# A change to a kernel

A Trainium2 kernel in raw Bass. Each change is traced through the code before it is run; then its result is given, and at the end why.

## The inputs

From the reference program:

~~~python
kernel_name = 'mk_decoder_postln_d2_seqx_r8_714a7e'
~~~

The reference program's inputs, by name, type and shape:

~~~text
x: float32 [8, 128, 256]
ctx_2048: float32 [8, 128, 256]
fside_S2_0: float32 [128]
L0_attn_w_qkv: float32 [256, 6144]
L0_attn_w_o: float32 [2048, 256]
L0_xattn_ssm_kernel: float32 [16, 256]
L0_xattn_D: float32 [16]
L0_ffn_gate: float32 [256, 32]
L0_ffn_gate_up_proj: float32 [32, 256, 192]
L0_ffn_down_proj: float32 [32, 96, 256]
L1_attn_wq: float32 [256, 256]
L1_attn_wk: float32 [64, 256]
L1_attn_wv: float32 [64, 256]
L1_attn_wo: float32 [256, 256]
L1_xattn_k: float32 [16, 256]
L1_ffn_Wg: float32 [704, 256]
L1_ffn_Wu: float32 [704, 256]
L1_ffn_Wd: float32 [256, 704]
L1_ffn_Wr: float32 [8, 256]
L1_ffn_Ag: float32 [8, 16, 256]
L1_ffn_Bg: float32 [8, 704, 16]
L1_ffn_Au: float32 [8, 16, 256]
L1_ffn_Bu: float32 [8, 704, 16]
L1_ffn_Ad: float32 [8, 16, 704]
L1_ffn_Bd: float32 [8, 256, 16]
~~~

## The kernel

This version passes the check below. Parts that the changes do not touch are left out, as marked.

~~~python
from contextlib import ExitStack
import concourse.bass as bass
from concourse import mybir
F32 = mybir.dt.float32
F32R = mybir.dt.float32r
BF16 = mybir.dt.bfloat16
U32 = mybir.dt.uint32
ALU = mybir.AluOpType
ACT = mybir.ActivationFunctionType
AX = mybir.AxisListType.X
P = 128
B, S, D = 8, 128, 256
DK = D // P
TOK = B * S
HALF = TOK // 2
EPS = 1e-5
NH, DH = 16, 128
CH, CI = 16, 8
NE0, TOP0, INTER = 32, 4, 96
NB0 = NE0 * INTER // P
NQ, NKV, HD = 32, 8, 8
REP = NQ // NKV
DFF, NE1, TOP1, RANK = 704, 8, 2, 16
FB = (DFF + P - 1) // P
# ... lines 25 to 27 left out
SHARED = ARENA - 4 * TOK - P
A_WO = 3 * DK * P
C_DOWN = 2 * DK * P
F_BASE = 2 * DK * P
# ... lines 32 to 37 stand in the diff
Q_W, Q_WS, K_W, K_WS, V_W, O_W = 0, D, 2 * D, 3 * D, 4 * D, 4 * D + NKV * HD
Q_COLS = O_W + D
C_ID, C_COS, C_SIN, C_CAUSAL, C_HQ = 0, P, 2 * P, 3 * P, 4 * P
# ... lines 41 to 46 stand in the diff
    eng.sem_inc(sem, 1)
def two_at_a_time(eng, n, body):
    body(0, 0)
    body(1, 1)
    with eng.Fori(1, n // 2 - 1) as i:
        body(2 * i, 0)
        body(2 * i + 1, 1)
    body(n - 2, 0)
    body(n - 1, 1)
def decoder_layers(nc, x_nat, x_t, ctx_t, w_attn0, wo_attn0, toep0, skip0, w_res, w_moe, w_down0, sel3, w_attn1, toep1, bias1,
                   w_ffn1, w_low, sel_low, w_bd, consts, out):
    with ExitStack() as ctx:
        def sb(name, shape, dt=F32):
            return ctx.enter_context(nc.sbuf_tensor(name, shape, dt))
        def sem(name):
            return ctx.enter_context(nc.semaphore(name))
        bank = ctx.enter_context(nc.psum_tensor("bank", [P, 8, 512], F32))
        xN = sb("xN", [P, B, D])
        rN = sb("rN", [P, B, D])
        xT = sb("xT", [P, DK, TOK])
        xTh = sb("xTh", [P, DK, TOK], F32R)
        xTl = sb("xTl", [P, DK, TOK], F32R)
        cst = sb("cst", [P, CONST_COLS])
        wres = sb("wres", [P, DK, R_COLS])
# ... lines 71 to 77 stand in the diff
        st = sb("st", [P, B, 6])
        mv = sb("mv", [P, B, 2])
        ve = sb("ve", [P, B])
        sd = sb("sd", [P, B])
        rstd = sb("rstd", [P, B])
        nmean = sb("nmean", [P, B // 2])
        shift = sb("shift", [P, B // 2])
# ... lines 85 to 91 stand in the diff
        top8 = sb("top8", [P, B, 8])
        idx8 = sb("idx8", [P, B, 8], U32)
        idxf = sb("idxf", [P, B, 8])
        we1 = sb("we1", [P, B, NE1])
# ... lines 96 to 109 stand in the diff
            sb_first("arena_start", [P, SHARED], F32)
            ones = sb_first("ones", [P, P])
            Eh = sb_first("Eh", [P, TOK])
# ... lines 113 to 116 left out
        cT = sb("cT", [P, DK, B, S])
# ... lines 118 to 120 left out
        def take(cols, fresh=False):
# ... lines 122 to 186 left out
        bd_in = sem("bd_in")
# ... lines 188 to 191 left out
        w_split = sem("w_split")
# ... lines 193 to 215 left out
        ln_var = sem("ln_var")
        ln_sd = sem("ln_sd")
        ln_scale = sem("ln_scale")
        ln_x0 = sem("ln_x0")
        ln_x1 = sem("ln_x1")
# ... lines 221 to 282 left out
        stack_act = sem("stack_act")
        stack_dve = sem("stack_dve")
        sel_low_in = sem("sel_low_in")
        sel_low_done = sem("sel_low_done")
        low_hi = sem("low_hi")
        low_split = sem("low_split")
        gate1_done = sem("gate1_done")
# ... lines 290 to 296 stand in the diff
        wrep_done = sem("wrep_done")
        wt_psum = sem("wt_psum")
        wt_evac = sem("wt_evac")
        dw_done = sem("dw_done")
        bd_done = sem("bd_done")
        dve_chain = sem("dve_chain")
        out_done = sem("out_done")
        hi_done = sem("hi_done")
        hi_first = sem("hi_first")
# ... lines 306 to 311 stand in the diff
        outring_in = [sem("outring_in0"), sem("outring_in1")]
        block = ctx.enter_context(nc.Block())
        @block.sync
        def _(sp):
            sp.dma_start(xT[:], x_t.rearrange("(k p) t -> p k t", p=P)).then_inc(xt_in, 16)
            def load_attn0(h, slot):
                sp.wait_ge(w_split, count(h - 1))
                settle(sp, sp_settled)
                sp.dma_start(ring[:, slot, 0:A_WO], w_attn0[h, :, :]).then_inc(ring_in[slot], 16)
                sp.wait_ge(wo_split, count(h - 1))
                settle(sp, sp_settled)
                sp.dma_start(outring[:, slot, :], wo_attn0[h, :, :]).then_inc(outring_in[slot], 16)
            load_attn0(0, 0)
            load_attn0(1, 1)
            sp.dma_start(xN[:], x_nat).then_inc(x_in, 16)
            sp.dma_start(cst[:], consts).then_inc(const_in, 16)
# ... lines 328 to 334 stand in the diff
                load_attn0(2 * i, 0)
                load_attn0(2 * i + 1, 1)
            def load_toep(src, layer, h, slot):
                sp.wait_ge(conv_done, count(2 * (CH * layer + h - 3)))
                settle(sp, sp_settled)
                flat = src[h, :, :]
                sp.dma_start(toep[:, slot, :], flat).then_inc(toep_in[slot], 16)
            def load_moe(n, slot):
                sp.wait_ge(w_split, NH + n - 1)
                settle(sp, sp_settled)
                sp.dma_start(ring[:, slot, 0:C_DOWN], w_moe[n, :, :]).then_inc(ring_in[slot], 16)
                sp.wait_ge(wo_split, NH + n - 1)
# ... lines 347 to 361 stand in the diff
            load_moe(0, 0)
            load_moe(1, 1)
            with sp.Fori(1, CH // 4) as i:
# ... lines 365 to 370 left out
            with sp.Fori(1, NB0 // 2) as i:
                load_moe(2 * i, 0)
                load_moe(2 * i + 1, 1)
            load_ffn1(0, 0)
            load_ffn1(1, 1)
            sp.dma_start(lowraw[:, 1, :], sel_low).then_inc(sel_low_in, 16)
            load_low(0, 0)
            with sp.Fori(1, CH // 4) as i:
                for slot in range(4):
# ... lines 380 to 391 stand in the diff
            sp.wait_ge(out_done, 32)
        @block.gpsimd
        def _(pool):
            def split_attn0(h, slot):
                pool.wait_ge(ring_in[slot], 8 * (h - slot) + 16)
                pool.wait_ge(proj_done, count(6 * (h - 1)))
                settle(pool, pool_settled)
                if isinstance(h, int) and h == 0:
                    pool.wait_ge(hi_first, 1)
                else:
                    pool.tensor_copy(ringh[:, slot, :], ring[:, slot, 0:A_WO]).then_inc(hi_done, 1)
                    pool.wait_ge(hi_done, h)
                pool.tensor_tensor(ringl[:, slot, :], ring[:, slot, 0:A_WO], ringh[:, slot, :].bitcast(F32),
                                   ALU.subtract).then_inc(w_split, 1)
# ... lines 406 to 410 left out
            def split_moe(n, slot):
                pool.wait_ge(ring_in[slot], 8 * (NH + n - slot) + 16)
                if isinstance(n, int) and n < 2:
                    pool.wait_ge(proj_done, 6 * NH)
                else:
                    pool.wait_ge(u_done, count(2 * (n - 1)))
                settle(pool, pool_settled)
                pool.tensor_copy(ringh[:, slot, 0:C_DOWN], ring[:, slot, 0:C_DOWN]).then_inc(hi_done, 1)
                pool.wait_ge(hi_done, NH + n)
                pool.tensor_tensor(ringl[:, slot, 0:C_DOWN], ring[:, slot, 0:C_DOWN],
                                   ringh[:, slot, 0:C_DOWN].bitcast(F32), ALU.subtract).then_inc(w_split, 1)
            def conv_products(layer, h, slot, left, right):
                pool.wait_ge(conv_done, count(2 * (CH * layer + h - 1)))
                for m in range(DK):
# ... lines 425 to 427 left out
                    pool.tensor_tensor(o, a, c, ALU.mult).then_inc(kv_done, 1)
# ... lines 429 to 445 left out
            pool.wait_ge(down_done, 2 * NB0)
# ... lines 447 to 460 left out
            def spread(b, slot):
                pool.wait_ge(scores1_done, count(NKV * (b - 1)))
# ... lines 463 to 471 left out
                for r in range(2):
# ... lines 473 to 475 left out
                    pool.tensor_tensor(kel[slot][:, r, :, :], k1, hq, ALU.mult).then_inc(ke_ready, 1)
# ... lines 477 to 495 left out
            with pool.Fori(1, CH // 2) as i:
# ... lines 497 to 499 left out
            for m in range(DK):
                sk = skr[:, m, :].unsqueeze(2).broadcast_to([P, B * CH, CI])
                ins = pool.tensor_tensor(bx1[:, m, :, :].rearrange("p b (h j) -> p (b h) j", j=CI),
                                         cT[:, m, :, :].rearrange("p b (h j) -> p (b h) j", j=CI), sk, ALU.mult)
            ins.then_inc(skip_add, 1)
            pool.wait_ge(a_psum, 1)
            pool.memset(adp[:], 0.0).then_inc(adp_zero, 1)
# ... lines 507 to 528 stand in the diff
            act.activation(ringh[:, 0, :], ring[:, 0, 0:A_WO], ACT.Copy).then_inc(hi_first, 1)
            def evac_q(h, slot, j):
                act.wait_ge(proj_done, 6 * h + 1 + j)
                act.wait_ge(s_done, count(2 * (h - 1)))
                act.activation(QT[:, slot, j * HALF:(j + 1) * HALF], bank[:, j, :], ACT.Copy)\
                    .then_inc(act_evac, 1)
            def evac_v(h, slot, j):
                act.wait_ge(proj_done, 6 * h + 5 + j)
                act.wait_ge(vc_done, count(2 * (h - 1)))
                act.activation(VT[:, slot, j * HALF:(j + 1) * HALF], bank[:, j, :], ACT.Copy)\
                    .then_inc(act_evac, 1)
            def exps(h, j):
                act.wait_ge(nmax_done, 2 * h + j + 1)
                act.wait_ge(el_done, count(2 * (h - 1) + j + 1))
                for b in range(4 * j, 4 * j + 4):
                    ins = act.activation(E[:, b * S:(b + 1) * S], bank[:, 2 + j, (b % 4) * S:(b % 4 + 1) * S], ACT.Exp,
                                         bias=nmax[:, b:b + 1], scale=DH ** -0.5, accum_out=rowsum[:, b:b + 1])
                ins.then_inc(exp_done, 1)
            def high_e(h, j):
                act.wait_ge(en_done, 2 * h + j + 1)
                act.wait_ge(csum_done, count(2 * (h - 1) + j + 1))
                half = slice(j * HALF, (j + 1) * HALF)
                act.activation(Eh[:, half], E[:, half], ACT.Copy).then_inc(eh_done, 1)
            def high_v(h, j):
                act.wait_ge(vc_done, 2 * h + j + 1)
                act.wait_ge(out0_done, h)
                half = slice(j * HALF, (j + 1) * HALF)
                act.activation(VTch[:, half], VTc[:, half], ACT.Copy).then_inc(vh_done, 1)
            def high_out(n, slot, used, at):
                act.wait_ge(outring_in[slot], 8 * (n - slot) + 16)
                act.wait_ge(used, at)
                act.activation(outh[:, slot, :], outring[:, slot, :], ACT.Copy).then_inc(wo_hi, 1)
            def head(h, slot):
                last = isinstance(h, int) and h == NH - 1
# ... lines 563 to 570 left out
                high_out(h, slot, out0_done, count(h - 1))
                high_v(h, 0)
                high_v(h, 1)
                if not last:
                    evac_v(h + 1, 1 - slot, 0)
                    evac_v(h + 1, 1 - slot, 1)
            for j in range(2):
                evac_q(0, 0, j)
# ... lines 579 to 595 stand in the diff
                    act.wait_ge(xt_psum, 4 * layer_norm + n + 1)
                    act.activation(xT[:, k, j * HALF:(j + 1) * HALF], bank[:, 2 * k + j, :], ACT.Copy)\
                        .then_inc(xt_act, 1)
                    if high:
                        act.activation(xTh[:, k, j * HALF:(j + 1) * HALF], bank[:, 2 * k + j, :], ACT.Copy)\
                            .then_inc(xt_high, 1)
            norm_and_turn(0)
            norm_and_turn(1, high=True)
            act.wait_ge(logits_shifted, 1)
            act.activation(e0, e0, ACT.Exp).then_inc(logits_exp, 1)
            def silus(n, slot):
                for j in range(2):
                    s = 2 * n + j
                    act.wait_ge(g_done, s + 1)
                    act.wait_ge(gu_done, count(s - 1))
                    act.activation(SG[:, j, :], bank[:, 3 * j, :], ACT.Silu).then_inc(silu_done, 1)
# ... lines 612 to 617 left out
                    act.wait_ge(down_done, count(s - 1))
# ... lines 619 to 621 left out
            def evac_pt(b, g):
                t = NKV * b + g
                act.wait_ge(turned, t + 1)
                act.wait_ge(weighed, count(t - 1))
# ... lines 626 to 644 left out
            def high_input(n):
                act.wait_ge(a_psum, n + 1)
                act.wait_ge(stack_psum, count(NE1 * (n - 1)))
                act.activation(ahl[:, n % 2, 0, :], bank[:, n, :], ACT.Copy).then_inc(a_hi, 1)
# ... lines 649 to 651 left out
            act.activation(we1[:], we1[:], ACT.Exp).then_inc(l1_exp, 1)
            for n in range(4):
                for e in range(0, NE1, 2):
                    act.wait_ge(stack_psum, NE1 * n + e + 1)
                    act.activation(astk[:, n // 2, e, (n % 2) * HALF:(n % 2 + 1) * HALF], bank[:, 4 + (e + 1) % 4, :],
# ... lines 657 to 674 stand in the diff
            def link(ins):
                chained[0] += 1
                ins.then_inc(dve_chain, 1)
                dve.wait_ge(dve_chain, chained[0])
            dve.wait_ge(xt_in, 16)
            for k in range(DK):
                ins = dve.tensor_copy(xTh[:, k, :], xT[:, k, :])
            link(ins)
            for k in range(DK):
                ins = dve.tensor_tensor(xTl[:, k, :], xT[:, k, :], xTh[:, k, :].bitcast(F32), ALU.subtract)
# ... lines 685 to 688 left out
            def evac_k(h, slot, j):
                dve.wait_ge(proj_done, 6 * h + 3 + j)
                dve.wait_ge(s_done, count(2 * (h - 1)))
                dve.tensor_copy(KT[:, slot, j * HALF:(j + 1) * HALF], bank[:, j, :]).then_inc(dve_evac, 1)
# ... lines 693 to 706 left out
            def low_e(h, j):
                dve.wait_ge(eh_done, 2 * h + j + 1)
                half = slice(j * HALF, (j + 1) * HALF)
                dve.tensor_tensor(El[:, half], E[:, half], Eh[:, half].bitcast(F32), ALU.subtract)\
                    .then_inc(el_done, 1)
            def low_v(h, j):
                dve.wait_ge(vh_done, 2 * h + j + 1)
                half = slice(j * HALF, (j + 1) * HALF)
# ... lines 715 to 720 left out
            def scale_v(h, slot, j):
                dve.wait_ge(csum_done, 2 * h + j + 1)
                dve.wait_ge(act_evac, 4 * h + 3 + j)
                dve.wait_ge(vl_done, count(2 * (h - 1) + j + 1))
                dve.tensor_tensor(VTc[:, j * HALF:(j + 1) * HALF], bank[:, 2 + j, :],
                                  VT[:, slot, j * HALF:(j + 1) * HALF], ALU.mult).then_inc(vc_done, 1)
            def head(h, slot):
                last = isinstance(h, int) and h == NH - 1
# ... lines 729 to 733 left out
                if not last:
# ... lines 735 to 738 left out
                if not last:
                    evac_k(h + 1, 1 - slot, 1)
                low_v(h, 0)
                scale_v(h, slot, 1)
                low_v(h, 1)
# ... lines 744 to 750 stand in the diff
                    dve.wait_ge(ln_x0, 4 * layer_norm)
                def add(q):
                    dve.wait_ge(produced, steps[q])
                    return dve.tensor_tensor(rN[:, 2 * q:2 * q + 2, :],
                                             bank[:, first_bank + q, :].rearrange("p (b d) -> p b d", b=2),
                                             xN[:, 2 * q:2 * q + 2, :], ALU.add)
                def statistics(j):
                    for b in range(4 * j, 4 * j + 4):
                        ins = dve.bn_stats(st[:, b, :], rN[:, b, :])
                    link(ins)
                    for b in range(4 * j, 4 * j + 4):
                        ins = dve.bn_aggr(mv[:, b, :], st[:, b, :])
# ... lines 763 to 784 stand in the diff
                for n, (k, j) in enumerate(((0, 0), (1, 0), (0, 1), (1, 1))):
                    dve.wait_ge(xt_high, 4 * n_split + n + 1)
                    half = slice(j * HALF, (j + 1) * HALF)
                    dve.tensor_tensor(xTl[:, k, half], xT[:, k, half], xTh[:, k, half].bitcast(F32), ALU.subtract)\
                        .then_inc(xt_hl, 1)
            norm(0, out0_banks, [1, 2, 3, 4])
            def conv_fix(layer, h, slot):
                dve.wait_ge(toep_in[slot], 4 * (CH * layer + h - slot) + 16)
                dve.scalar_tensor_tensor(toep[:, slot, 0:P], ident, dskip[:, bass.ds(h, 1)], toep[:, slot, 0:P],
                                         ALU.mult, ALU.add).then_inc(toep_fix, 1)
            def conv_reduce(layer, h, slot, gate):
                for l in range(DK):
                    s = 2 * (CH * layer + h) + l
                    dve.wait_ge(conv_done, s + 1)
                    dve.wait_ge(osum_done, count(s - 1))
                    g = gate[:, l, :, bass.ds(CI * h, CI)].unsqueeze(3).broadcast_to([P, B, CI, CI])
                    dve.tensor_tensor(prod[:, l, :].rearrange("p (b j i) -> p b i j", b=B, j=CI),
                                      bank[:, 2 * slot + l, :].rearrange("p (b i j) -> p b i j", b=B, i=CI),
                                      g, ALU.mult).then_inc(prod_done, 1)
# ... lines 804 to 829 left out
            def chosen(values, n, top, mask, scratch):
# ... lines 831 to 838 left out
                for r in range(top):
                    at = idxf[:, :, r:r + 1].broadcast_to([P, B, n])
# ... lines 841 to 857 left out
            dve.tensor_tensor(rw3[:, :, 2, :], rest, rw3[:, :, 1, :], ALU.subtract).then_inc(rw3_done, 1)
            dve.wait_ge(rwt_psum, 1)
            dve.tensor_copy(rwT[0:3 * NE0, :], bank[0:3 * NE0, 5, :].bitcast(BF16)).then_inc(rwt_done, 1)
            def experts(n, slot):
                for j in range(2):
# ... lines 863 to 865 left out
                    dve.tensor_tensor(H1[:, j, :], bank[:, 1, :], SG[:, j, :], ALU.mult).then_inc(gu_done, 1)
                    dve.wait_ge(r_done, s + 1)
                    dve.wait_ge(gu_done, s + 1)
                    dve.wait_ge(hl_done, count(s - 1))
                    dve.tensor_tensor(HT[:, j, :], bank[:, 2, :], H1[:, j, :], ALU.mult).then_inc(h_done, 1)
# ... lines 871 to 882 left out
            for w in range(2):
                for r in range(2):
                    for j in range(2):
                        for dst, table in ((TC, cos), (TS, sin)):
                            dve.wait_ge(qkv_psum, n + 1)
                            dve.tensor_tensor(dst[:, w, r, 4 * j:4 * j + 4, :],
                                              bank[:, n % 4, :].rearrange("p (b t) -> p b t", b=4),
                                              table, ALU.mult).then_inc(rope_done, 1)
# ... lines 891 to 904 left out
            def rotate_q(b, slot):
                dve.wait_ge(rope_done, 16)
                dve.wait_ge(scores1_done, count(NKV * (b - 1)))
# ... lines 908 to 932 left out
            def attn1(b, slot):
                for g in range(NKV):
# ... lines 935 to 941 left out
                    dve.wait_ge(turned, count(t - 3))
# ... lines 943 to 965 left out
            for m in range(DK):
                ins = dve.tensor_tensor(oT[:, m, :, :], oT[:, m, :, :], bx1[:, m, :, :], ALU.add)
            ins.then_inc(sum_done, 1)
            norm(4, ot_psum, [5, 6, 7, 8])
            split_x(2)
            dve.wait_ge(sel_low_in, 16)
            dve.tensor_copy(selp[:].rearrange("p e h c -> p (e h c)"), lowraw[:, 1, :]).then_inc(sel_low_done, 1)
# ... lines 973 to 980 stand in the diff
                dve.wait_ge(low_hi, 4 * f + q + 1)
                low = bstk[P // 2:P, slot, q * QL:(q + 1) * QL]
                dve.tensor_tensor(low, lowraw[P // 2:P, slot, q * QL:(q + 1) * QL], low.bitcast(F32), ALU.subtract)\
                    .then_inc(low_split, 1)
            for q in range(4):
                stack_high(0, 0, q)
            def low_input(n):
                dve.wait_ge(a_hi, n + 1)
                dve.tensor_tensor(ahl[:, n % 2, 1, :], bank[:, n, :], ahl[:, n % 2, 0, :].bitcast(F32),
                                  ALU.subtract).then_inc(a_lo, 1)
# ... lines 991 to 999 left out
            for n in range(4):
                for e in range(1, NE1, 2):
                    dve.wait_ge(stack_psum, NE1 * n + e + 1)
                    dve.tensor_copy(astk[:, n // 2, e, (n % 2) * HALF:(n % 2 + 1) * HALF], bank[:, 4 + (e + 1) % 4, :])\
                        .then_inc(stack_dve, 1)
# ... lines 1005 to 1007 left out
            link(dve.tensor_reduce(s1[:], we1[:], AX, ALU.add))
            link(dve.reciprocal(r1[:], s1[:]))
            link(dve.tensor_scalar(r1[:], r1[:], SCALING, None, ALU.mult))
            chosen(we1[:], NE1, TOP1, hit1[:], rest1[:])
            link(dve.tensor_tensor(we1[:], we1[:], hit1[:], ALU.mult))
# ... lines 1013 to 1041 stand in the diff
            def split_product(o, slot, col, j):
                for k in range(DK):
                    wc = slice(col + k * P, col + (k + 1) * P)
                    pe.matmul(o, ringh[:, slot, wc], xTh[:, k, halves[j]], start=(k == 0), stop=False)
                    pe.matmul(o, ringh[:, slot, wc], xTl[:, k, halves[j]], start=False, stop=False)
                    ins = pe.matmul(o, ringl[:, slot, wc], xTh[:, k, halves[j]], start=False, stop=(k == DK - 1))
                return ins
            def project(h, slot, c):
                if c == 0:
                    pe.wait_ge(w_split, h + 1)
                if c < 4:
                    pe.wait_ge(act_evac, count(4 * h - 1 + c))
                else:
                    pe.wait_ge(dve_evac, count(2 * h + c - 3))
                split_product(bank[:, c % 2, :], slot, (c // 2) * DK * P, c % 2).then_inc(proj_done, 1)
            def scores(h, slot, j):
                pe.wait_ge(act_evac, 4 * h + 1 + j)
                pe.wait_ge(dve_evac, 2 * h + 1 + j)
                pe.wait_ge(vc_done, count(2 * h - 1 + j))
# ... lines 1061 to 1065 left out
            def key_weights(h, j):
                pe.wait_ge(el_done, 2 * h + j + 1)
                half = slice(j * HALF, (j + 1) * HALF)
                pe.matmul(bank[:, 2 + j, :], ones[:], Eh[:, half], start=True, stop=False)
                pe.matmul(bank[:, 2 + j, :], ones[:], El[:, half], start=False, stop=True).then_inc(csum_done, 1)
# ... lines 1071 to 1110 left out
            def turn(layer_norm):
                for b in range(B):
                    pe.wait_ge(ln_x1 if b >= 4 else ln_x0, 4 * layer_norm + b % 4 + 1)
# ... lines 1114 to 1120 left out
            def conv(layer, h, slot):
# ... lines 1122 to 1127 left out
                pe.wait_ge(prod_done, count(2 * n - 2))
# ... lines 1129 to 1169 left out
            def down(n, slot, j):
                s = 2 * n + j
                if j == 0:
                    pe.wait_ge(wo_split, NH + n + 1)
# ... lines 1174 to 1181 left out
            def experts(n, slot):
                pe.wait_ge(w_split, NH + n + 1)
                for j in range(2):
                    s = 2 * n + j
                    start = isinstance(n, int) and n == 0
                    if not (start and j == 1):
                        pe.wait_ge(silu_done, count(s - 1))
                        split_product(bank[:, 3 * j, :], slot, 0, j).then_inc(g_done, 1)
                    pe.wait_ge(gu_done, s)
                    split_product(bank[:, 1, :], slot, DK * P, j).then_inc(u_done, 1)
                    if start and j == 0:
                        split_product(bank[:, 3, :], slot, 0, 1).then_inc(g_done, 1)
# ... lines 1194 to 1208 left out
            for w in range(2):
                for r in range(2):
                    for j in range(2):
                        for col in ((Q_W, Q_WS), (K_W, K_WS))[w]:
                            pe.wait_ge(rope_done, count(n - 3))
# ... lines 1214 to 1231 left out
            def scores1(b, slot, g):
# ... lines 1233 to 1236 left out
                pe.wait_ge(shifted, count(t - 3))
# ... lines 1238 to 1246 left out
            def turn_probs(b, slot, g):
                t = NKV * b + g
                pe.wait_ge(exp1_done, t + 1)
                pe.wait_ge(turned_out, count(t - 1))
# ... lines 1251 to 1253 left out
            def weigh(b, slot, g):
# ... lines 1255 to 1258 left out
                for q in range(REP):
                    c = (REP * g + q) * (HD + 1)
                    ins = pe.matmul(bank[:, 4 + slot, c:c + HD + 1], PT[:, g % 2, q * S:(q + 1) * S],
                                    Vn[:, b, g, :], start=(g == 0 and q == 0), stop=(g == NKV - 1 and q == REP - 1),
                                    skip_group_check=True)
# ... lines 1264 to 1301 left out
            for n in range(4):
                pe.wait_ge(xt_hl, 10 + 2 * (n % 2))
                for k in range(DK):
                    cols = slice((n // 2) * P, (n // 2 + 1) * P)
# ... lines 1306 to 1316 left out
            for n in range(4):
                pe.wait_ge(a_lo, n + 1)
                for e in range(NE1):
# ... lines 1320 to 1322 left out
                    if e % 2 == 0:
                        pe.wait_ge(stack_act, count(m // 2 - 1))
                    else:
                        pe.wait_ge(stack_dve, count(m // 2 - 1))
                    o = bank[:, 4 + (e + 1) % 4, :]
                    pe.matmul(o, selp[:, e, 0, :], ahl[:, n % 2, 0, :], start=True, stop=False)
                    pe.matmul(o, selp[:, e, 1, :], ahl[:, n % 2, 1, :], start=False, stop=True).then_inc(stack_psum, 1)
# ... lines 1330 to 1390 stand in the diff
    import numpy as np
    import concourse.bacc as bacc
    from concourse.bass_utils import run_bass_kernel_spmd
# ... lines 1394 to 1396 left out
    def toeplitz(k):
        padded = np.zeros((CH, P - 1 + D), np.float32)
        padded[:, P - 1:] = k
        at = P - 1 - np.arange(P)[:, None] + np.arange(D)[None, :]
        return padded[:, at]
# ... lines 1402 to 1425 left out
    w_ffn1 = np.concatenate([stationary(a["L1_ffn_Wg"]), stationary(a["L1_ffn_Wu"]),
                             padded(a["L1_ffn_Wd"].T), padded(a["L1_ffn_Ad"].reshape(P, DFF).T)], axis=2)
    w_bd = a["L1_ffn_Bd"].transpose(0, 2, 1).reshape(P, D)
# ... lines 1429 to 1437 left out
    selp = np.zeros((P, NE1, 2, 4, 2, RANK), np.float32)
# ... lines 1439 to 1463 left out
~~~

## The check

Each version is built for the chip and then run in the instruction-level simulator with its race detector on. The run must end, and the outputs must be finite and agree with the reference within bounds. A version can fail by a data race, a semaphore race, a deadlock, NaN or inf, wrong values, a read of memory that it has not written, or a refusal by the build. The simulator fills memory that was never written with NaN and refuses most reads of bytes that still belong to an earlier tile. The race detector takes semaphore waits and drains, with what follows from them, as order. Queue order serves between TensorE's matmuls and transposes, except in the row-tile case below; on another engine it does not order a compute instruction's write after an earlier compute instruction's read, whatever the distance. It also counts as data races, when nothing orders them, two engines on one PSUM bank and 32-partition quadrant, reads included; two matmuls from different row tiles of one tiling mode into one bank and quadrant; and two Pool instructions in which different Q7 cores both read or both write the same 16 partitions, the cores being counted from each operand's start partition. A wait on an engine's compute instruction covers its earlier compute instructions. Most reads of SBUF or PSUM bytes last written under another tensor's name are refused, padding included.

## Change 1, to the kernel above

~~~diff
--- before.py
+++ after.py
@@ -32,6 +32,9 @@
 F_WD = F_BASE
 F_AD = F_WD + D
 F_COLS = F_AD + P
+F_RING = F_BASE + P
+EH = NE1 // 2
+VAR = NE1 + 1
 LOW = 2 * NE1 * P
 R_GATE, R_WR, R_AG, R_AU = 0, NE0, NE0 + NE1, NE0 + NE1 + P
 R_COLS = R_AU + P
@@ -41,6 +44,7 @@
 C_GROUP = C_HQ + REP
 C_IOTA = C_GROUP + NKV // 2
 CONST_COLS = C_IOTA + NE0
+GATE, UP = (2, 0), (3, 1)
 def count(value):
     return max(value, 0) if isinstance(value, int) else value
 def settle(eng, sem):
@@ -71,7 +75,7 @@
         agh = sb("agh", [P, DK, 2 * P], F32R)
         agl = sb("agl", [P, DK, 2 * P], F32R)
         bd = sb("bd", [P, D])
-        ring = sb("ring", [P, 2, F_COLS])
+        ring = sb("ring", [P, 2, A_WO])
         outring = sb("outring", [P, 2, D])
         ringh = sb("ringh", [P, 2, A_WO], F32R)
         ringl = sb("ringl", [P, 2, A_WO], F32R)
@@ -85,7 +89,7 @@
         ident = cst[:, C_ID:C_ID + P]
         lowraw = sb("lowraw", [P, 2, LOW])
         SF = sb("SF", [P, 2, 512])
-        HF = sb("HF", [P, 2, 512])
+        HB = sb("HB", [P, 2, 512])
         m1 = sb("m1", [P, B])
         r1 = sb("r1", [P, B])
         s1 = sb("s1", [P, B])
@@ -96,14 +100,19 @@
         hit1 = sb("hit1", [P, B, NE1])
         rest1 = sb("rest1", [P, B, NE1])
         wrep = rN[:, 0:B // 2, :].rearrange("p n (c r) -> p (n c) r", r=RANK)
+        later = [xT[:, f // 2, (f % 2) * 512:(f % 2 + 1) * 512] for f in range(4)]
+        later += [rN[:, 4 + 2 * f:6 + 2 * f, :].rearrange("p a d -> p (a d)") for f in range(2)]
         with ExitStack() as last_stage:
             def sb_last(name, shape, dt=F32):
                 return last_stage.enter_context(nc.sbuf_tensor(name, shape, dt))
             astk = sb_last("astk", [P, 2, NE1, TOK], F32R)
             bstk = sb_last("bstk", [P, 2, LOW], F32R)
-            ahl = sb_last("ahl", [P, 2, 2, HALF], F32R)
-            selp = sb_last("selp", [P, NE1, 2, P], F32R)
-            adp = sb_last("adp", [P, 2, NE1, P])
+            adp = sb_last("adp", [P, 2, NE1, 32])
+            with ExitStack() as stacking:
+                ahl = stacking.enter_context(nc.sbuf_tensor("ahl", [P, 2, 2, HALF], F32R))
+                selp = stacking.enter_context(nc.sbuf_tensor("selp", [P, NE1, 2, P], F32R))
+            HF = sb_last("HF", [P, 2, 6, 512])
+            wd1 = sb_last("wd1", [P, FB, D])
         with ExitStack() as first_stages:
             def sb_first(name, shape, dt=F32R):
                 return first_stages.enter_context(nc.sbuf_tensor(name, shape, dt))
@@ -290,7 +299,11 @@
         up1_done = sem("up1_done")
         f_silu = sem("f_silu")
         f_mul = sem("f_mul")
-        f_down = sem("f_down")
+        f_adp = sem("f_adp")
+        f_wd = sem("f_wd")
+        wd_in = sem("wd_in")
+        stack_hi = sem("stack_hi")
+        stack_lo = sem("stack_lo")
         adp_zero = sem("adp_zero")
         adp_done = sem("adp_done")
         we1_done = sem("we1_done")
@@ -306,6 +319,7 @@
         const_conv = sem("const_conv")
         pool_settled = sem("pool_settled")
         sp_settled = sem("sp_settled")
+        ad_in = sem("ad_in")
         ring_in = [sem("ring_in0"), sem("ring_in1")]
         toep_in = [sem("toep_in0"), sem("toep_in1"), sem("toep_in2"), sem("toep_in3")]
         lowraw_in = [sem("lowraw_in0"), sem("lowraw_in1")]
@@ -328,7 +342,11 @@
             sp.dma_start(cT[:], ctx_t.rearrange("(k p) b s -> p k b s", p=P)).then_inc(ctx_in, 16)
             sp.dma_start(wres[:], w_res).then_inc(wres_in, 16)
             sp.dma_start(wq1[:], w_attn1).then_inc(wq1_in, 16)
-            sp.dma_start(bd[:], w_bd).then_inc(bd_in, 16)
+            for h in range(2):
+                for m in range(EH):
+                    e = EH * h + m
+                    sp.dma_start(bd[32 * m + RANK * h:32 * m + RANK * (h + 1), :], w_bd[RANK * e:RANK * (e + 1), :])\
+                        .then_inc(bd_in, 16)
             sp.dma_start(dskip[:], skip0.partition_broadcast(P)).then_inc(skip0_in, 16)
             sp.dma_start(bias_bc[:], bias1.partition_broadcast(P)).then_inc(bias1_in, 16)
             with sp.Fori(1, NH // 2) as i:
@@ -347,15 +365,16 @@
                 settle(sp, sp_settled)
                 sp.dma_start(outring[:, slot, :], w_down0[n, :, :]).then_inc(outring_in[slot], 16)
             def load_ffn1(f, slot):
-                if isinstance(f, int) and f < 2:
-                    sp.wait_ge(w_split, NH + NB0 + f - 1)
-                else:
-                    sp.wait_ge(f_down, 18 * (f - 1))
-                settle(sp, sp_settled)
-                sp.dma_start(ring[:, slot, :], w_ffn1[f, :, :]).then_inc(ring_in[slot], 16)
+                sp.wait_ge(w_split, NH + NB0 + f - 1)
+                if f >= 2:
+                    sp.wait_ge(adp_done, f - 1)
+                sp.dma_start(ring[:, slot, 0:F_BASE], w_ffn1[f, :, 0:F_BASE]).then_inc(ring_in[slot], 16)
+                sp.dma_start(ring[:, slot, F_BASE:F_RING], w_ffn1[f, :, F_AD:F_AD + P]).then_inc(ad_in, 16)
             def load_low(f, slot):
-                sp.wait_ge(low_split, count(4 * (f - 1)))
-                settle(sp, sp_settled)
+                if f == 2:
+                    sp.wait_ge(low_split, 4)
+                elif f > 2:
+                    sp.wait_ge(stack_lo, 2 * (f - 2))
                 sp.dma_start(lowraw[:, slot, :], w_low[f, :, :]).then_inc(lowraw_in[slot], 16)
             for h in range(4):
                 load_toep(toep0, 0, h, h)
@@ -380,12 +399,13 @@
                     load_toep(toep1, 1, 4 * i + slot, slot)
             sp.wait_ge(sel_low_done, 1)
             load_low(1, 1)
-            with sp.Fori(1, FB // 2) as i:
-                load_low(2 * i, 0)
-                load_ffn1(2 * i, 0)
-                load_low(2 * i + 1, 1)
-                load_ffn1(2 * i + 1, 1)
-            for j, done in ((0, ln_x0), (1, ln_x1)):
+            sp.wait_ge(stack_act, 2 * NE1)
+            sp.wait_ge(stack_dve, 2 * NE1)
+            sp.dma_start(wd1[:], w_ffn1[:, :, F_WD:F_WD + D].rearrange("f p d -> p f d")).then_inc(wd_in, 16)
+            for f in range(2, FB):
+                load_low(f, f % 2)
+                load_ffn1(f, f % 2)
+            for j, done in ((1, ln_x0), (0, ln_x1)):
                 sp.wait_ge(done, 6 * B // 2)
                 half = slice(j * B // 2, (j + 1) * B // 2)
                 sp.dma_start(out[:, half, :], xN[:, half, :]).then_inc(out_done, 16)
@@ -507,22 +527,40 @@
             pool.wait_ge(adp_zero, 1)
             def split_ffn1(f, slot):
                 pool.wait_ge(ring_in[slot], 8 * (NH + NB0 + f - slot) + 16)
-                pool.wait_ge(up1_done, count(18 * (f - 1)))
-                settle(pool, pool_settled)
+                if f >= 2:
+                    pool.wait_ge(up1_done, 2 * VAR * (f - 2) + 2)
                 pool.tensor_copy(ringh[:, slot, 0:F_BASE], ring[:, slot, 0:F_BASE]).then_inc(hi_done, 1)
                 pool.wait_ge(hi_done, NH + NB0 + f)
                 pool.tensor_tensor(ringl[:, slot, 0:F_BASE], ring[:, slot, 0:F_BASE],
                                    ringh[:, slot, 0:F_BASE].bitcast(F32), ALU.subtract).then_inc(w_split, 1)
-                pool.wait_ge(f_down, count(18 * (f - 1)))
-                settle(pool, pool_settled)
-                pool.tensor_copy(adp[:, slot, :, :].rearrange("p e (c r) -> p (e c) r", r=RANK)[:, ::NE1 + 1, :],
-                                 ring[:, slot, F_AD:F_AD + P].rearrange("p (e r) -> p e r", r=RANK))\
-                    .then_inc(adp_done, 1)
-            split_ffn1(0, 0)
-            split_ffn1(1, 1)
-            with pool.Fori(1, FB // 2) as i:
-                split_ffn1(2 * i, 0)
-                split_ffn1(2 * i + 1, 1)
+            def spread_ad(f, slot):
+                pool.wait_ge(ad_in, 16 * (f + 1))
+                if f >= 2:
+                    pool.wait_ge(f_adp, 4 * (f - 1))
+                for h in range(2):
+                    e = slice(EH * h, EH * (h + 1))
+                    raw = ring[:, slot, F_BASE + h * P // 2:F_BASE + (h + 1) * P // 2]
+                    ins = pool.tensor_copy(adp[:, slot, e, RANK * h:RANK * (h + 1)],
+                                           raw.rearrange("p (m r) -> p m r", r=RANK))
+                ins.then_inc(adp_done, 1)
+            def stack_weights(f, slot):
+                pool.wait_ge(lowraw_in[slot], 8 * (f - slot) + 16)
+                if f >= 2:
+                    pool.wait_ge(up1_done, 2 * VAR * (f - 1))
+                for q in range(2):
+                    cols = slice(q * NE1 * P, (q + 1) * NE1 * P)
+                    pool.tensor_copy(bstk[:, slot, cols], lowraw[:, slot, cols]).then_inc(stack_hi, 1)
+                for q in range(2):
+                    pool.wait_ge(stack_hi, 2 * f)
+                    low = bstk[P // 2:P, slot, q * NE1 * P:(q + 1) * NE1 * P]
+                    pool.tensor_tensor(low, lowraw[P // 2:P, slot, q * NE1 * P:(q + 1) * NE1 * P], low.bitcast(F32),
+                                       ALU.subtract).then_inc(stack_lo, 1)
+            for f in range(FB):
+                split_ffn1(f, f % 2)
+                spread_ad(f, f % 2)
+                if f > 0:
+                    stack_weights(f, f % 2)
+                    pool.wait_ge(stack_lo, 2 * f)
         @block.scalar
         def _(act):
             act.wait_ge(ring_in[0], 16)
@@ -579,17 +617,18 @@
             for j in range(2):
                 evac_v(0, 0, j)
             two_at_a_time(act, NH, head)
-            def norm_and_turn(layer_norm, turn=True, high=False):
+            def norm_and_turn(layer_norm, turn=True, high=False, lead=0):
                 def deviations(j):
                     half = slice(j * B // 2, (j + 1) * B // 2)
-                    act.wait_ge(ln_var, 2 * layer_norm + j + 1)
+                    act.wait_ge(ln_var, 2 * layer_norm + (j != lead) + 1)
                     act.activation(sd[:, half], ve[:, half], ACT.Sqrt).then_inc(ln_sd, 1)
-                deviations(0)
+                deviations(lead)
                 act.wait_ge(ln_scale, layer_norm + 1)
-                for b in range(B // 2):
-                    act.activation(xN[:, b, :], rN[:, b, :], ACT.Identity, bias=shift[:, b:b + 1],
+                for i in range(B // 2):
+                    b = lead * B // 2 + i
+                    act.activation(xN[:, b, :], rN[:, b, :], ACT.Identity, bias=shift[:, i:i + 1],
                                    scale=rstd[:, b:b + 1]).then_inc(ln_x0, 1)
-                deviations(1)
+                deviations(1 - lead)
                 if not turn:
                     return
                 for n, (k, j) in enumerate(((0, 0), (1, 0), (0, 1), (1, 1))):
@@ -657,18 +696,15 @@
                                    ACT.Copy).then_inc(stack_act, 1)
                 if n < 2:
                     high_input(n + 2)
-            def silus1(f, slot):
-                for c in range(2):
-                    for e in range(NE1 + 1):
-                        k = 18 * f + 9 * c + e
-                        act.wait_ge(gate1_done, k + 1)
-                        act.wait_ge(f_mul, count(k - 1))
-                        act.activation(SF[:, (c + e) % 2, :], bank[:, 0, :], ACT.Silu).then_inc(f_silu, 1)
-            two_at_a_time(act, FB, silus1)
+            for k in range(2 * VAR * FB):
+                act.wait_ge(gate1_done, k + 1)
+                if k >= 2:
+                    act.wait_ge(f_mul, k - 1)
+                act.activation(SF[:, k % 2, :], bank[:, GATE[k % 2], :], ACT.Silu).then_inc(f_silu, 1)
             for c in range(2):
                 act.wait_ge(wt_psum, c + 1)
                 act.activation(SF[:, c, :], bank[:, c, :], ACT.Copy).then_inc(wt_evac, 1)
-            norm_and_turn(5, turn=False)
+            norm_and_turn(5, turn=False, lead=1)
         @block.vector
         def _(dve):
             chained = [0]
@@ -744,7 +780,7 @@
             evac_k(0, 0, 0)
             evac_k(0, 0, 1)
             two_at_a_time(dve, NH, head)
-            def norm(layer_norm, produced, steps, first_bank=4):
+            def norm(layer_norm, produced, steps, first_bank=4, lead=0):
                 if layer_norm == 0:
                     dve.wait_ge(x_in, 16)
                 if layer_norm > 0:
@@ -763,22 +799,22 @@
                     link(ins)
                     half = slice(4 * j, 4 * j + 4)
                     dve.tensor_scalar(ve[:, half], mv[:, half, 1], EPS, None, ALU.add).then_inc(ln_var, 1)
-                    if j == 0:
+                    if j == lead:
                         link(dve.tensor_scalar(nmean[:], mv[:, half, 0], -1.0, None, ALU.mult))
                 def deviation_inverse(j):
                     half = slice(4 * j, 4 * j + 4)
-                    dve.wait_ge(ln_sd, 2 * layer_norm + j + 1)
+                    dve.wait_ge(ln_sd, 2 * layer_norm + (j != lead) + 1)
                     link(dve.reciprocal(rstd[:, half], sd[:, half]))
-                add(0)
-                link(add(1))
-                statistics(0)
-                add(2)
-                link(add(3))
-                deviation_inverse(0)
-                dve.tensor_tensor(shift[:], nmean[:], rstd[:, 0:4], ALU.mult).then_inc(ln_scale, 1)
-                statistics(1)
-                deviation_inverse(1)
-                for b in range(4, B):
+                add(2 * lead)
+                link(add(2 * lead + 1))
+                statistics(lead)
+                add(2 - 2 * lead)
+                link(add(3 - 2 * lead))
+                deviation_inverse(lead)
+                dve.tensor_tensor(shift[:], nmean[:], rstd[:, 4 * lead:4 * lead + 4], ALU.mult).then_inc(ln_scale, 1)
+                statistics(1 - lead)
+                deviation_inverse(1 - lead)
+                for b in range(4 - 4 * lead, B - 4 * lead):
                     dve.tensor_scalar(xN[:, b, :], rN[:, b, :], mv[:, b, 0:1], rstd[:, b:b + 1],
                                       ALU.subtract, ALU.mult).then_inc(ln_x1, 1)
             def split_x(n_split):
@@ -973,8 +1009,7 @@
             QL = LOW // 4
             def stack_high(f, slot, q):
                 if q == 0:
-                    dve.wait_ge(lowraw_in[slot], 8 * (f - slot) + 16)
-                    dve.wait_ge(up1_done, count(18 * (f - 1)))
+                    dve.wait_ge(lowraw_in[slot], 16)
                 cols = slice(q * QL, (q + 1) * QL)
                 dve.tensor_copy(bstk[:, slot, cols], lowraw[:, slot, cols]).then_inc(low_hi, 1)
             def stack_low(f, slot, q):
@@ -1013,29 +1048,37 @@
             dve.tensor_tensor(we1[:], we1[:], r1[:].unsqueeze(2).broadcast_to([P, B, NE1]), ALU.mult)\
                 .then_inc(we1_done, 1)
             dve.wait_ge(we1_done, 1)
-            dve.tensor_copy(wrep.rearrange("p (b e) r -> p b e r", b=B),
-                            we1[:].unsqueeze(3).broadcast_to([P, B, NE1, RANK])).then_inc(wrep_done, 1)
-            def gated(f, slot):
-                for c in range(2):
-                    for e in range(NE1 + 1):
-                        k = 18 * f + 9 * c + e
-                        dve.wait_ge(f_silu, k + 1)
-                        dve.wait_ge(up1_done, k + 1)
-                        dve.wait_ge(f_down, count(k - 1))
-                        dve.tensor_tensor(HF[:, (c + e) % 2, :], bank[:, 1, :], SF[:, (c + e) % 2, :], ALU.mult)\
-                            .then_inc(f_mul, 1)
-                        if not isinstance(f, int) or f + 1 < FB:
-                            if c == 1 and e < 4:
-                                stack_high(f + 1, 1 - slot, e)
-                            elif c == 1 and e < NE1:
-                                stack_low(f + 1, 1 - slot, e - 4)
-            two_at_a_time(dve, FB, gated)
-            dve.wait_ge(f_down, 18 * FB)
+            for h in range(2):
+                ins = dve.tensor_copy(wrep.rearrange("p (b m h) r -> p b m h r", b=B, m=EH)[:, :, :, h, :],
+                                      we1[:, :, EH * h:EH * (h + 1)].unsqueeze(3).broadcast_to([P, B, EH, RANK]))
+            ins.then_inc(wrep_done, 1)
+            def gated(f, e, c):
+                k = 2 * (VAR * f + e) + c
+                if e == 0:
+                    if c == 0:
+                        h = later[f]
+                    else:
+                        if f >= 2:
+                            dve.wait_ge(f_wd, f - 1)
+                        h = HB[:, f % 2, :]
+                else:
+                    n = NE1 * f + e - 1
+                    if n >= 6:
+                        dve.wait_ge(f_adp, 2 * ((n - 6) // EH) + c + 1)
+                    h = HF[:, c, n % 6, :]
+                dve.wait_ge(f_silu, k + 1)
+                dve.wait_ge(up1_done, k + 1)
+                dve.tensor_tensor(h, bank[:, UP[c], :], SF[:, c, :], ALU.mult).then_inc(f_mul, 1)
+            for f in range(FB):
+                for e in range(VAR):
+                    for c in range(2):
+                        gated(f, e, c)
+            dve.wait_ge(f_adp, 4 * FB)
+            dve.wait_ge(f_wd, FB)
             for c in range(2):
                 dve.wait_ge(wt_evac, c + 1)
-                dve.tensor_tensor(xT[:, 0, c * HALF:(c + 1) * HALF], bank[:, 6 + c, :], SF[:, c, :], ALU.mult)\
-                    .then_inc(dw_done, 1)
-            norm(5, bd_done, [1, 2, 3, 4], first_bank=2)
+                dve.tensor_tensor(HB[:, c, :], bank[:, 6 + c, :], SF[:, c, :], ALU.mult).then_inc(dw_done, 1)
+            norm(5, bd_done, [3, 4, 1, 2], first_bank=2, lead=1)
         @block.tensor
         def _(pe):
             halves = [slice(0, HALF), slice(HALF, TOK)]
@@ -1330,61 +1373,69 @@
             pe.wait_ge(stack_act, 2 * NE1)
             pe.wait_ge(stack_dve, 2 * NE1)
             pe.wait_ge(xt_hl, 12)
-            def down1(f, slot, c, e):
-                pe.wait_ge(f_mul, 18 * f + 9 * c + e + 1)
-                first = isinstance(f, int) and f == 0
-                if e == 0:
-                    for b in range(4 * c, 4 * c + 4):
-                        ins = pe.matmul(bank[:, 2 + b // 2, (b % 2) * D:(b % 2 + 1) * D],
-                                        HF[:, c, (b % 4) * S:(b % 4 + 1) * S], ring[:, slot, F_WD:F_WD + D],
-                                        start=(first and b % 2 == 0), stop=False, skip_group_check=True)
-                else:
-                    if c == 0 and e == 1:
-                        pe.wait_ge(adp_done, f + 1)
-                    ins = pe.matmul(bank[:, 6 + c, :], adp[:, slot, e - 1, :], HF[:, (c + e) % 2, :],
-                                    start=(first and e == 1), stop=(isinstance(f, int) and f == FB - 1 and e == NE1),
-                                    skip_group_check=True)
-                ins.then_inc(f_down, 1)
-            def two_before(f, slot, c, e):
-                n = (NE1 + 1) * c + e - 2
-                if n >= 0:
-                    return f, slot, n // (NE1 + 1), n % (NE1 + 1)
-                return None if isinstance(f, int) and f == 0 else (f - 1, 1 - slot, 1, NE1 + 1 + n)
+            def variant(f, slot, e):
+                for c in range(2):
+                    k = 2 * (VAR * f + e) + c
+                    for g, (at, done) in enumerate(((GATE[c], gate1_done), (UP[c], up1_done))):
+                        if k >= 2:
+                            if g == 0:
+                                pe.wait_ge(f_silu, k - 1)
+                            else:
+                                pe.wait_ge(f_mul, k - 1)
+                        if e == 0:
+                            ins = split_product(bank[:, at, :], slot, g * DK * P, c)
+                        else:
+                            w = (g * NE1 + e - 1) * P
+                            ins = pe.matmul(bank[:, at, :], bstk[:, slot, w:w + P], astk[:, g, e - 1, halves[c]],
+                                            start=False, stop=True, skip_group_check=True)
+                        ins.then_inc(done, 1)
+            def down_ranks(f, slot, half):
+                pe.wait_ge(adp_done, f + 1)
+                for c in range(2):
+                    pe.wait_ge(f_mul, 2 * (VAR * f + EH * (half + 1)) + c + 1)
+                    for m in range(EH):
+                        e = EH * half + m
+                        ins = pe.matmul(bank[32 * m:32 * (m + 1), 6 + c, :], adp[:, slot, e, :],
+                                        HF[:, c, (NE1 * f + e) % 6, :], start=(f == 0 and half == 0),
+                                        stop=(f == FB - 1 and half == 1), skip_group_check=True)
+                    ins.then_inc(f_adp, 1)
+            def down_base(f, c, h):
+                for b in range(4 * c, 4 * c + 4):
+                    ins = pe.matmul(bank[:, 2 + b // 2, (b % 2) * D:(b % 2 + 1) * D], h[:, (b % 4) * S:(b % 4 + 1) * S],
+                                    wd1[:, f, :], start=(f == 0 and b % 2 == 0), stop=False, skip_group_check=True)
+                return ins
             def ffn1(f, slot):
                 pe.wait_ge(w_split, NH + NB0 + f + 1)
-                pe.wait_ge(low_split, 4 * (f + 1))
-                for c in range(2):
-                    for e in range(NE1 + 1):
-                        k = 18 * f + 9 * c + e
-                        for g, done in ((0, gate1_done), (1, up1_done)):
-                            if g == 0:
-                                pe.wait_ge(f_silu, k)
-                            else:
-                                pe.wait_ge(f_mul, k)
-                            if e == 0:
-                                ins = split_product(bank[:, g, :], slot, g * DK * P, c)
-                            else:
-                                w = (g * NE1 + e - 1) * P
-                                ins = pe.matmul(bank[:, g, :], bstk[:, slot, w:w + P], astk[:, g, e - 1, halves[c]],
-                                                start=False, stop=True, skip_group_check=True)
-                            ins.then_inc(done, 1)
-                            last = two_before(f, slot, c, e)
-                            if g == 0 and last:
-                                down1(*last)
-            two_at_a_time(pe, FB, ffn1)
-            down1(FB - 1, 1, 1, NE1 - 1)
-            down1(FB - 1, 1, 1, NE1)
+                if f == 0:
+                    pe.wait_ge(low_split, 4)
+                else:
+                    pe.wait_ge(stack_lo, 2 * f)
+                for e in range(VAR):
+                    variant(f, slot, e)
+                    if e == 1 and f > 0:
+                        down_ranks(f - 1, 1 - slot, 1)
+                    if e == 2:
+                        pe.wait_ge(wd_in, 16)
+                        pe.wait_ge(f_mul, 2 * VAR * f + 2)
+                        down_base(f, 1, HB[:, f % 2, :]).then_inc(f_wd, 1)
+                    if e == 6:
+                        down_ranks(f, slot, 0)
+            for f in range(FB):
+                ffn1(f, f % 2)
+            down_ranks(FB - 1, 1, 1)
+            for f in range(FB):
+                down_base(f, 0, later[f])
             pe.wait_ge(wrep_done, 1)
             for c in range(2):
                 for t in range(4):
                     w = rN[:, 2 * c:2 * c + 2, :].rearrange("p a d -> p (a d)")[:, t * P:(t + 1) * P]
                     ins = pe.transpose(bank[:, c, t * P:(t + 1) * P], w, ident)
                 ins.then_inc(wt_psum, 1)
-            pe.wait_ge(bd_in, 16)
-            for b in range(B):
+            pe.wait_ge(bd_in, 16 * NE1)
+            for b in (4, 5, 6, 7, 0, 1, 2, 3):
                 pe.wait_ge(dw_done, b // 4 + 1)
-                ins = pe.matmul(bank[:, 2 + b // 2, (b % 2) * D:(b % 2 + 1) * D], xT[:, 0, b * S:(b + 1) * S], bd[:],
-                                start=False, stop=True, skip_group_check=True)
+                ins = pe.matmul(bank[:, 2 + b // 2, (b % 2) * D:(b % 2 + 1) * D], HB[:, b // 4, (b % 4) * S:(b % 4 + 1) * S],
+                                bd[:], start=False, stop=True, skip_group_check=True)
                 if b % 2 == 1:
                     ins.then_inc(bd_done, 1)
 def kernel(**inputs):
~~~

### Trace

1. The hunks, in order.
   - Constants: F_RING=640, EH=4, VAR=9, GATE=(2,0), UP=(3,1). `ring` shrinks from 896 to 768 columns (A_WO). `HF` leaves the main pool and `HB` takes its size.
   - Last stage: `adp` becomes [P,2,8,32]; `ahl` and `selp` are released early, and `HF` [P,2,6,512] and `wd1` [P,6,256] follow. `later` views xT and rN.
   - Semaphores: `f_down` goes; `f_adp`, `f_wd`, `wd_in`, `stack_hi`, `stack_lo` and one `ad_in` come.
   - SP: eight `bd` DMAs, new `load_ffn1`/`load_low` waits, the `wd1` load, an unrolled tail, swapped output halves.
   - Pool: `split_ffn1`, `spread_ad`, `stack_weights`.
   - ACT: flat silu loop, `lead` in the norm. DVE: `norm` with `lead`, `gated`, `wrep` order, HB product.
   - PE: `variant`, `down_ranks`, `down_base`, tail order.

2. Gate and up banks. With k=2(9f+e)+c, PE waits `f_silu` k-1 and `f_mul` k-1 before rewriting the banks of the same c. At k=2 it needs silu 0 and product 0; at k=107 it needs 106 of each. ACT rewrites `SF[:, k % 2, :]` after `f_mul` k-1, which covers the product k-2 that read it. Banks 0-3 previously held the a_psum results, and PE reaches k=0 only after `stack_act` 16 and `stack_dve` 16. No conflict here.

3. Do the down banks collide? `down_base(f, 1, ...)` writes banks 4 and 5, free after the stack waits. The c=0 sums use banks 2 and 3, which are gate/up banks, but only after `down_ranks(FB - 1, 1, 1)` has waited `f_mul` 2·53+2=108, the total. Starts at b=0 and b=2 clear banks 2 and 3 once, and the odd b then overwrites cleared bits. In banks 6 and 7 each m writes its own quadrant 32m, starting once at f=0, half 0. This holds.

4. HF ring. Expert n reuses slot n%6 and waits `f_adp` ≥ 2·((n-6)//4)+c+1. For n=6 that is group 0, issued after variant e=6, which needs only n≤5 products. For n=10 (f=1, e=3) it is group 1, issued after e=1 of f=1. For n=47 it is group 10, issued after e=6 of f=5. No cycle forms. HB waits `f_wd` f-1 from f=2, matching its two slots.

5. New names and aliases. HF and wd1 lie over `ahl`/`selp` and beyond; DVE's first HF write follows PE's stack waits, and SP loads wd1 after both stack waits. The last stage takes 65536+16384+2048+24576+6144=114688 B, against 106496 before. ARENA is not printed, so the enclosing total cannot be formed. `later[0..3]` writes xT after its reads in `split_x(2)`, ordered by `xt_hl` 12 through PE and ACT. `later[4..5]` lies in rN[:,4:8], separate from wrep in rN[:,0:4]; norm 5 overwrites these only after `bd_done`.

6. Rank layout. Expert e=4h+m has adp columns 16h..16h+15 and lands at rows 32m+16h. `bd` and `wrep` "(b m h)" use the same rows. `bd_in` is waited at 128, the sum of all eight DMAs, so partial order among them does not matter there.

7. Pool stacking. `stack_hi` rises by 2 per f from f=1, so waiting 2f covers both copies. For f≥2 the slot waits `up1_done` 18(f-1), which ends variant f-2. `lowraw` slots each have their own semaphore: f=1 waits 16, f=2 waits 32; load f=3 waits `stack_lo` 2. These counts fit.

8. The Ad columns. `load_ffn1` issues two DMAs: `...then_inc(ring_in[slot], 16)` and `ring[:, slot, F_BASE:F_RING] ... .then_inc(ad_in, 16)`. The first semaphore is per slot; the second is shared by both slots. The reader is `pool.wait_ge(ad_in, 16 * (f + 1))`. Can the increments of f=1 meet the wait meant for f=0?

9. Timeline, with NH=16 and NB0=24. `load_ffn1(0, 0)` waits `w_split` ≥39 and issues Ad 0 into slot 0. `load_ffn1(1, 1)` waits `w_split` ≥40, a MoE split; the `f >= 2` clause is skipped. Nothing between them waits for Ad 0 to land, so both DMAs can be in flight on `ad_in`. Pool then waits `ad_in` ≥16 in `spread_ad(0, 0)`. `ring_in[0]` belongs to a different DMA, so passing it does not prove Ad 0 has landed.

10. Does issue from one queue order them? The Trainium skill's DMA page says completion is not FIFO per issuing engine, since up to 16 engines finish independently, and that two in-flight DMAs sharing one semaphore let a wait pass early; it calls for one semaphore per in-flight slot. Eight increments from each DMA can already make 16. The suspicion stands.

11. Middle trip. `load_ffn1(2, 0)` waits `w_split` 41 and `adp_done` 1, which concern f=0 only. By these two waits alone, Ad 2 may be in flight beside Ad 1, and `spread_ad(1, 1)` waits for 32, which increments of Ad 2 could then help reach. At f=5 the load waits `adp_done` 4, leaving Ad 4 and Ad 5 overlapping against the wait for 80. The mixture recurs.

12. Remaining places. Norm 5 with lead=1: steps [3,4,1,2] match PE's b order 4..7, 0..3; `ln_x0` 24 gates output half 1, and `ln_x1` 24 half 0. HB products wait `f_adp` 24 and `f_wd` 6. adp reuse waits `f_adp` 4(f-1), two increments per half. ring's Ad region is reloaded after `adp_done` f-1. No second fault found.

13. Weighing. Arithmetic, bank use and slot reuse trace through; the fault is `ad_in`. Its consequence is an unordered read of ring by Pool, but the nearer description is a wait that increments of two DMAs can meet, present whatever the timing. The forecast is a semaphore race at the first `ad_in` wait. The main doubt is whether the detector treats DMAs of one queue as completing in order.

Verdict before the run: it fails with a semaphore race (chance of passing: 13 in 100).

### Result

The version failed with a semaphore race.

~~~text
SemaphoreRace: Pool (I-722) waits for semaphore $232 ad_in >= 48, which can be met by SP (I-336) (incremented it to 48) and also by SP (I-342) (incremented it to 64): on hardware the wait may pass after either.
~~~

## Trying a fix

Steps 8 to 11 already found this fault. Semaphore $232 is the shared `ad_in`; the wait for 48 is the one in `spread_ad(2, 0)`, and the increments to 48 and 64 are those of Ad 2 and Ad 3. The repair is one counter per ring slot.

~~~diff
--- before.py
+++ after.py
@@ -320,5 +320,5 @@
         pool_settled = sem("pool_settled")
         sp_settled = sem("sp_settled")
-        ad_in = sem("ad_in")
+        ad_in = [sem("ad_in0"), sem("ad_in1")]
         ring_in = [sem("ring_in0"), sem("ring_in1")]
         toep_in = [sem("toep_in0"), sem("toep_in1"), sem("toep_in2"), sem("toep_in3")]
@@ -370,5 +370,5 @@
                     sp.wait_ge(adp_done, f - 1)
                 sp.dma_start(ring[:, slot, 0:F_BASE], w_ffn1[f, :, 0:F_BASE]).then_inc(ring_in[slot], 16)
-                sp.dma_start(ring[:, slot, F_BASE:F_RING], w_ffn1[f, :, F_AD:F_AD + P]).then_inc(ad_in, 16)
+                sp.dma_start(ring[:, slot, F_BASE:F_RING], w_ffn1[f, :, F_AD:F_AD + P]).then_inc(ad_in[slot], 16)
             def load_low(f, slot):
                 if f == 2:
@@ -535,5 +535,5 @@
                                    ringh[:, slot, 0:F_BASE].bitcast(F32), ALU.subtract).then_inc(w_split, 1)
             def spread_ad(f, slot):
-                pool.wait_ge(ad_in, 16 * (f + 1))
+                pool.wait_ge(ad_in[slot], 8 * (f - slot) + 16)
                 if f >= 2:
                     pool.wait_ge(f_adp, 4 * (f - 1))
~~~

Each slot now counts 16, 32, 48. The next Ad load of a slot waits for `adp_done` at f-1, which follows the Pool wait and copy for f-2, so no later increment can meet an earlier wait. One more semaphore is needed; $232 suggests room below 256. `lowraw_in` and `ring_in` are already per slot. The remaining risk is a second fault that the first hid, such as one in the Pool stacking or the overlaid tiles. Chance of passing: 85 in 100.

The patched version passed the check.

The run confirms that a counter for each ring slot closes the race, and the check finds no second fault; the patched version was not run on a chip. The patch cures the fault: Pool now waits for the Ad block of its own slot. It adds no order between loads and keeps the two Ad loads in flight together, at the price of one more semaphore.

## Why change 1 failed

The rule is that of the Trainium skill's DMA page, and the message fits it: a DMA's increment arrives as separate engine completions, and two in-flight DMAs on one semaphore can fill an earlier count together. The load of f=3 waits for `w_split` 42 and `adp_done` 2, and `load_low(3, 1)` before it for `stack_lo` 2, that is, for Pool's work on f=0 and f=1. None of these needs the f=2 Ad block to have landed.

Before the change, the Ad columns came with the rest of `ring[:, slot, :]` in one DMA, counted on `ring_in[slot]`, so the other slot's load could not add to their count.

A chip would be harmed by the skill page's account: Pool could copy stale Ad columns of `ring`. No chip run is shown.

The trace in hindsight. The forecast was right. Steps 8 to 10 decided it: a shared `ad_in` beside the per-slot `ring_in`, and no completion order on one queue.

Step 13 is false in "a semaphore race at the first `ad_in` wait": the message names the third wait (f=2). The trace never worked that pair; step 11 took the waits at 32 (f=1) and 80 (f=4).

Steps 9 and 11 leave the waits at 16 and 32 unsettled. The message does not name them; the `settle(sp, sp_settled)` in the layer-1 `load_toep` is only `eng.sem_inc(sem, 1)` and waits for nothing. The doubt about queue order in the detector is settled for this wait: it does not count the increments of Ad 2 and Ad 3 as ordered, though both DMAs are on one queue.

To carry over. When loads into alternating slots share one DMA semaphore, check for each wait whether the next slot's load can be issued before the awaited one has landed; if it can, increments of both may meet the wait: one cure is to order that load after the awaited one has landed, another to give each slot its own semaphore, recompute the wait counts, and check that a slot's next load comes after the wait for its last one.
